# A change to a kernel

A Trainium2 kernel in raw Bass. Each change is traced through the code before it is run; then its result is given, and at the end why.

## The inputs

From the reference program:

~~~python
kernel_name = 'mk_pixart_resid_d4_seqx_r8_f18e18'
~~~

The reference program's inputs, by name, type and shape:

~~~text
x: float32 [4, 512, 128]
ctx_1024: float32 [4, 77, 128]
condB_pt: float32 [4]
condB_tau: float32 [4]
fside_BxS2_0: float32 [4, 77]
_lenS2: int32 [4]
L0_xcond_W_a: float32 [128, 128]
L0_xcond_W_c: float32 [128, 256]
L0_ffn_gw: float32 [128, 32]
L0_ffn_gb: float32 [32]
L0_ffn_w1: float32 [32, 128, 64]
L0_ffn_b1: float32 [32, 64]
L0_ffn_w3: float32 [32, 128, 64]
L0_ffn_b3: float32 [32, 64]
L0_ffn_w2: float32 [32, 64, 128]
L0_ffn_b2: float32 [32, 128]
L0_ffn_sw1: float32 [128, 128]
L0_ffn_sb1: float32 [128]
L0_ffn_sw3: float32 [128, 128]
L0_ffn_sb3: float32 [128]
L0_ffn_sw2: float32 [128, 128]
L0_ffn_sb2: float32 [128]
L1_xcond_Wq: float32 [128, 128]
L1_xcond_bq: float32 [128]
L1_xcond_Wk: float32 [128, 128]
L1_xcond_bk: float32 [128]
L1_xcond_Wv: float32 [128, 128]
L1_xcond_bv: float32 [128]
L1_xcond_Wo: float32 [128, 128]
L1_xcond_bo: float32 [128]
L1_ffn_router_w: float32 [8, 128]
L1_ffn_w1: float32 [8, 128, 512]
L1_ffn_w2: float32 [8, 512, 128]
L2_xcond_Wq: float32 [128, 128]
L2_xcond_bq: float32 [128]
L2_xcond_Wk: float32 [128, 128]
L2_xcond_bk: float32 [128]
L2_xcond_Wv: float32 [128, 128]
L2_xcond_bv: float32 [128]
L2_xcond_Wo: float32 [128, 128]
L2_xcond_bo: float32 [128]
L2_ffn_controller: float32 [128, 16, 4]
L2_ffn_f1: float32 [128, 16, 4, 64]
L2_ffn_f2: float32 [16, 4, 64, 128]
L2_ffn_bias: float32 [16, 4, 64]
L3_xcond_W_a: float32 [128, 128]
L3_xcond_W_c: float32 [128, 256]
L3_ffn_Wr: float32 [128, 8]
L3_ffn_br: float32 [8]
L3_ffn_ln_g: float32 [128]
L3_ffn_ln_b: float32 [128]
L3_ffn_W1: float32 [8, 128, 512]
L3_ffn_b1: float32 [8, 512]
L3_ffn_W2: float32 [8, 512, 128]
L3_ffn_b2: float32 [8, 128]
~~~

## The kernel

This version passes the check below. Parts that the changes do not touch are left out, as marked.

~~~python
import numpy as np
from contextlib import ExitStack
import concourse.bass as bass
from concourse import mybir
BATCH, SEQ, D, KEYS = 4, 512, 128, 77
P = 128
TPC = SEQ // P
NT = BATCH * TPC
E0, F0 = 32, 64
PAIRS = E0 // 2
E1, F1 = 8, 512
FC = F1 // P
HEADS, DK = 16, 8
ES, FS, GRP = 64, 64, 16
GPT = P // GRP
NG = NT * GPT
CHOICES = {1: 2, 3: 1}
SCATTERED = {1: 16 * TPC * CHOICES[1], 3: 16 * TPC * (CHOICES[1] + CHOICES[3])}
BLOCKS = {l: NT * k + E1 - 1 for l, k in CHOICES.items()}
GROUPS_OF_BLOCKS = {l: -(-b // 4) for l, b in BLOCKS.items()}
MAX_ROWS = 4 * max(GROUPS_OF_BLOCKS.values()) * P
# ... lines 22 to 27 stand in the diff
SMALL = [("ctxT", P, BK), ("pt", P, BATCH), ("tau", P, BATCH), ("delta", 1, BK)]
for _l in (0, 3):
    SMALL += [(f"waT{_l}", P, P), (f"wcT{_l}", P, 2 * P)]
for _l in (1, 2):
    SMALL += [(f"w{_n}T{_l}", P, P) for _n in "qkvo"]
    SMALL += [(f"b{_n}{_l}", P, 1) for _n in "qk"] + [(f"b{_n}{_l}", 1, P) for _n in "vo"]
SMALL += [("gw", P, E0), ("gb", 1, E0), ("b1_0", P, PAIRS), ("b3_0", P, PAIRS), ("b2_0", E0, P),
          ("sw1", P, P), ("sw3", P, P), ("sw2", P, P), ("sb1", P, 1), ("sb3", P, 1), ("sb2", P, 1),
          ("rwT", P, E1), ("ctrl", P, 2 * ES), ("bias2", P, ES // 2), ("wr", P, E1), ("br", 1, E1),
          ("b1_3", P, E1 * FC), ("lng", P, 1), ("lnb", P, 1)]
OFFSET, _at = {}, 0
for _n, _r, _c in SMALL:
    OFFSET[_n] = (_at, _r, _c)
    _at += _c
SMALL_COLS = _at
FIRST_COLS = OFFSET["waT3"][0]
WINDOW_ATT, GATED, HEADS_ATT, TOPK, CHOICE = range(5)
LAYERS = [(WINDOW_ATT, 0), (GATED, 0), (HEADS_ATT, 1), (TOPK, 1), (HEADS_ATT, 2), (CHOICE, 2),
          (WINDOW_ATT, 3), (TOPK, 3)]
CHOICE_AHEAD = 3
DVE_SCALED = {0, 4 * 3 + 2, 4 * 3 + 3, 4 * 4, 4 * 7, 4 * 7 + 1, 4 * 7 + 2, 4 * 7 + 3}
NORM_BUFFERS = 3
BUSY_LOAD, BUSY_NORM = 8, 9
VALUE_BANKS = {1: (5, 6, 2), 2: (0, 1, 2)}
TURN_AT, BACK_AT, GATES_AT = 2, 5, 12
ROUTE_AT, CHOOSE_STEPS = 4, 6
STEPS, BIAS_AT, SPREAD_RING = PAIRS + 1, 8, 8
A_BANKS, C_BANKS = (0, 1, 4), (2, 3, 5)
STRIPS, PER_STRIP = 4, HEADS // 4
PIECE = 103
PIECES = 3
KEYS_STRIP = PIECE * PIECES
ROUNDS = [[(0, 0), (1, 0), (2, 0)], [(3, 0), (0, 1), (1, 1)], [(2, 1), (3, 1), (0, 2)], [(1, 2), (2, 2), (3, 2)]]
SPLITS = 3
AUX = SPLITS * PER_STRIP + SPLITS
PREPS = [("KT", 1, 0), ("KT", 2, 0)] + [("aux", 0, c) for c in range(BATCH)]
PREP_AT = (0, 1, 8, 9, 10, 11)
VALUE_PREPS = {l: [("V", l, i) for i in range(PIECES)] for l in (1, 2)}
ROWS3 = BK + 4 * P + E1
def build(nc, x_in, small_in, lens_in, w13_in, w2_in, l1w1_in, l1w2_in, f1_in, f2_in, l3w1_in,
# ... lines 68 to 72 left out
    with ctx:
# ... lines 74 to 122 left out
        ones_b = sb("ones_b", [P, P], bf16)
# ... lines 124 to 220 left out
        gates_dram = [nc.dram_tensor(f"gates{c}", (E0, SEQ), f32).ap() for c in range(BATCH)]
# ... lines 222 to 225 left out
        BANKS = ctx.enter_context(nc.psum_tensor("banks", [P, 8, 512], f32))
        PS = [BANKS[:, i, :] for i in range(8)]
        bank_full = [sem(f"bank_full{i}") for i in range(8)]
        bank_free = [sem(f"bank_free{i}") for i in range(8)]
        SCORES_T, SCORES, SCORES_B, OUTS = "scoresT", "scores", "scoresB", "outs"
        GROUPS = {SCORES_T: (0, 1, 2), SCORES: (3, 4), SCORES_B: (0, 1), OUTS: (5, 6)}
        group_full = {g: sem(f"{g}_full") for g in GROUPS}
        group_free = {g: sem(f"{g}_free") for g in GROUPS}
        done_before = {1: 0, 3: BLOCKS[1] - GROUPS_OF_BLOCKS[1]}
        turn = {}
        fillings = {b: 0 for b in [*range(8), *GROUPS]}
        vacated = {}
        def claim(pe, bank, key):
            if bank in vacated:
                pe.wait_ge(*vacated[bank])
            fillings[bank] += 1
            vacated[bank] = (bank_free[bank], fillings[bank])
            turn[key] = (bank_full[bank], bank_free[bank], fillings[bank], PS[bank])
            return PS[bank]
        def claim_group(pe, group, key):
            for at in {vacated[b] for b in GROUPS[group] if b in vacated}:
                pe.wait_ge(*at)
            fillings[group] += 1
            for b in GROUPS[group]:
                vacated[b] = (group_free[group], fillings[group])
            turn[key] = (group_full[group], group_free[group], fillings[group], None)
        def full(eng, key):
            has, _, n, bank = turn[key]
            eng.wait_ge(has, n)
            return bank
        def drained(eng, key):
            _, left, n, _ = turn[key]
            eng.wait_ge(left, n)
        def chunk(c):
            return slice(c * SEQ, (c + 1) * SEQ)
        def tile_(t):
            return slice(t * P, (t + 1) * P)
        def normed_rows(n):
            return XR[:, n % BATCH] if layers[n // BATCH][0] in (TOPK, CHOICE) else XN[:, n % 2]
        def scaled_rows(n):
            return sem(f"ln_scaled{n // BATCH}"), TPC * (n % BATCH + 1)
        def group_of(c, k):
            return SCORES_B if c == 0 and k % 2 else SCORES
        block = ctx.enter_context(nc.Block())
        @block.tensor
# ... lines 271 to 278 stand in the diff
                last.then_inc(bank_full[7], 1)
            pe.wait_ge(sem("ident_ready"), 2)
            pe.wait_ge(sem("first_loaded"), 16)
            pe.wait_ge(sem("ones_ready"), 1)
            def window_prep(l, b):
                bank = claim(pe, b, ("Mk", l))
                mm(bank[:, 0:BK], small(f"waT{l}"), small("ctxT")).then_inc(bank_full[b], 1)
                bank = claim(pe, b + 1, ("Vw", l))
                for i in range(BATCH):
                    last = mm(bank[0:KEYS, tile_(i)], small("ctxT")[:, i * KEYS:(i + 1) * KEYS],
# ... lines 289 to 299 stand in the diff
                if what == "KT":
                    last = mm(bank[:, 0:BK], small(f"wkT{l}"), small("ctxT"))
                elif what == "V":
                    if l == 1 and i == 0:
                        pe.wait_ge(sem("ctx4_ready"), 1)
                        pe.wait_ge(sem("delta_ready"), 1)
                    bv = rows3[:, BK + (l + 1) * P:BK + (l + 2) * P]
                    mm(bank[0:PIECE, :].rearrange("p (c n) -> p c n", c=BATCH), ones_b[0:96, 0:PIECE],
                       bv.unsqueeze(1).to_broadcast([96, BATCH, P]), stop=False)
                    for c in range(BATCH):
                        last = mm(bank[0:PIECE, tile_(c)], ctx4[:, c, i * PIECE:(i + 1) * PIECE], small(f"wvT{l}"),
                                  start=False, stop=c == BATCH - 1)
                else:
                    if i == 0:
                        pe.wait_ge(sem("delta_ready"), 1)
                        pe.wait_ge(sem("masks_ready"), 1)
                    last = mm(bank[:, 0:PER_STRIP * KEYS], place3[:], rows3[:, i * KEYS:(i + 1) * KEYS].unsqueeze(1)
                              .to_broadcast([96, PER_STRIP, KEYS]))
                last.then_inc(bank_full[b], 1)
            def window_layer(s, l):
                def front(c):
                    n = 4 * s + c
                    if c or not s:
# ... lines 323 to 328 stand in the diff
                    for t in range(TPC):
                        last = mm(bank[:, t * KEYS:(t + 1) * KEYS], XNT[:, tile_(4 * c + t)],
                                  Mk[l][:, c * KEYS:(c + 1) * KEYS])
                    last.then_inc(bank_full[b], 1)
# ... lines 333 to 338 stand in the diff
                    last.then_inc(bank_full[b], 1)
# ... lines 340 to 345 stand in the diff
                    for t in range(TPC):
                        mm(bank[:, tile_(t)], eT[:, c % 2, tile_(t)], Vw[l][:, c, :], stop=False)
                        last = mm(bank[:, tile_(t)], XNT[:, tile_(4 * c + t)], small(f"wcT{l}")[:, P:2 * P],
                                  start=False)
                    last.then_inc(bank_full[b], 1)
                ahead = layers[s + 1:s + 2] == [(TOPK, 3)]
                logits, count = routing(s + 1, 3)
                gated_next = layers[s + 1:s + 2] == [(GATED, 0)]
                gate_logits, _ = gates(s + 1)
                front(0)
                if s == 0:
                    pe.wait_ge(sem("small_loaded"), 16)
                front(1)
                for i in range(1, BATCH + (3 if ahead else 1)):
                    c = i - 2
# ... lines 361 to 367 stand in the diff
                        logits(c)
# ... lines 369 to 375 stand in the diff
            def gates(s):
                def logits(c):
                    bank = claim(pe, 7, ("lg", s, c))
                    drained(pe, ("xt", 4 * s + c))
                    for t in range(TPC):
                        mm(bank[:, t * E0:(t + 1) * E0], XNT[:, tile_(4 * c + t)], small("gw"), stop=False)
                        last = mm(bank[:, t * E0:(t + 1) * E0], ones_row[:], small("gb"), start=False)
                    last.then_inc(bank_full[7], 1)
                def gatesT(c):
                    bank = claim(pe, 7, ("cwT", s, c))
                    pe.wait_ge(sem("cw_ready"), c + 1)
                    for t in range(TPC):
                        last = nc.tensor.transpose(bank[0:E0, tile_(t)], cw[:, c % 2, t, :], ident[:])
                    last.then_inc(bank_full[7], 1)
                return logits, gatesT
            def gated_back(c):
                bank = claim(pe, 7, ("ob", c))
                drained(pe, ("oT", c))
                for t in range(TPC):
                    last = nc.tensor.transpose(bank[:, tile_(t)], outT[:, tile_(t)], ident[:])
                last.then_inc(bank_full[7], 1)
            def gated_layer(s):
                logits, gatesT = gates(s)
                def up(c, k):
                    xc = XNT[:, chunk(c)]
                    i = k - 1
                    w1 = SLOT[0][:, i * P:(i + 1) * P] if k else small("sw1")
                    w3 = SLOT[0][:, 2048 + i * P:2048 + (i + 1) * P] if k else small("sw3")
                    r = (c * STEPS + k) % 3
                    mm(claim(pe, A_BANKS[r], ("A", c, k))[:], w1, xc).then_inc(bank_full[A_BANKS[r]], 1)
                    mm(claim(pe, C_BANKS[r], ("C", c, k))[:], w3, xc).then_inc(bank_full[C_BANKS[r]], 1)
                def down(c, k):
                    if k == 0:
                        claim(pe, 6, ("oT", c))
                        drained(pe, ("C", c, 0))
                    else:
                        pe.wait_ge(sem("h_ready"), c * PAIRS + k)
                    if c == 0 and k == 1:
                        pe.wait_ge(sem("w2_loaded"), 16)
                    w2 = SLOT[1][:, (k - 1) * P:k * P] if k else small("sw2")
                    last = mm(PS[6][:], w2, H1[:, (c * STEPS + k) % 2, :], start=k == 0, stop=k == PAIRS)
                    last.then_inc(sem("h_used"), 1) if k < PAIRS else last.then_inc(bank_full[6], 1)
                    if k == BIAS_AT:
                        drained(pe, ("cwT", s, c))
                        mm(PS[6][:], small("b2_0"), cwT[:, c % 2, :], start=False, stop=False)
                for c in range(BATCH):
                    for k in range(STEPS):
                        if c == 0 and k == 1:
                            gatesT(0)
                            pe.wait_ge(sem("w13_loaded"), 16)
                        up(c, k)
                        if k == BACK_AT and c:
                            gated_back(c - 1)
                        if c + 1 < BATCH:
                            if k == TURN_AT:
                                prep_xt(4 * s + c + 1)
                            if k == TURN_AT + 1:
                                logits(c + 1)
                            if k == GATES_AT:
                                gatesT(c + 1)
                        elif k == 12:
                            prep_xt(4 * (s + 1))
                        elif k == 13:
                            query(s + 1, layers[s + 1][1], 0)
                        if c + 1 == BATCH and k in PREP_AT:
                            heads_prep(PREPS[PREP_AT.index(k)])
                        if k:
                            down(c, k - 1)
                    down(c, PAIRS)
            def routing(s, l):
                w = CHOICES[l] * E1
                logits_bank, count_bank = (7, 7) if l == 1 else (6, 5)
                def logits(c):
                    n = 4 * s + c
                    if l == 1 and c == BATCH - 1:
                        prep_xt(n)
                    bank = claim(pe, logits_bank, ("rl", s, c))
                    if l == 3:
                        mm(bank[:, 0:TPC * E1].rearrange("p (t e) -> p t e", t=TPC), ones_b[0:96, :],
                           rows3[:, BK + 4 * P:ROWS3].unsqueeze(1).to_broadcast([96, TPC, E1]), stop=False)
                    drained(pe, ("xt", n))
                    for t in range(TPC):
                        last = mm(bank[:, t * E1:(t + 1) * E1], XNT[:, tile_(4 * c + t)],
                                  small("rwT" if l == 1 else "wr"), start=l == 1, stop=l == 1 or t == TPC - 1)
# ... lines 460 to 465 stand in the diff
                    for t in range(TPC):
                        one = ohb[:, t, 0:w]
                        if t + 1 < TPC:
                            mm(out_[:, t + 1:TPC, :], ones_b[:], one.unsqueeze(1).to_broadcast([P, TPC - 1 - t, w]),
                               start=False, stop=False, skip_group_check=True)
                        last = mm(bank[:, TPC * w:(TPC + 1) * w], ones_b[:], one, start=False,
                                  stop=t == TPC - 1, skip_group_check=True)
                    last.then_inc(bank_full[count_bank], 1)
                return logits, count
            def query(s, l, c):
                bank = claim(pe, 7, ("q", s, c))
                drained(pe, ("xt", 4 * s + c))
                mm(bank[:], small(f"wqT{l}"), XNT[:, chunk(c)]).then_inc(bank_full[7], 1)
            def strip(g, rows=32):
                return slice(32 * g, 32 * g + rows)
            def heads_layer(s, l):
                def scores(c, k):
                    group = group_of(c, k)
                    claim_group(pe, group, ("S", s, c, k))
                    b = GROUPS[group][0]
                    if k == 0:
                        drained(pe, ("q", s, c))
                        if c == 0:
                            pe.wait_ge(sem("kbd_ready"), 2)
                            drained(pe, PREPS[-1])
                    for i in range(2):
                        g = 2 * (k % 2) + i
                        mm(PS[b + i][:, 0:PER_STRIP * KEYS], onesm[strip(g, AUX), :],
                           auxw[strip(g, AUX), c, 0:PER_STRIP * KEYS], stop=False)
                    for i in range(2):
                        g = 2 * (k % 2) + i
                        last = mm(PS[b + i][:, 0:PER_STRIP * KEYS], qT[strip(g), c % 3, tile_(k // 2)],
                                  kbd[l][strip(g), c, 0:PER_STRIP * KEYS], start=False)
                    last.then_inc(group_full[group], 1)
                def maxT(c):
                    bank = claim(pe, 7, ("mT", s, c))
                    pe.wait_ge(sem(f"max_split{s}"), c + 1)
                    for t in range(TPC):
# ... lines 504 to 510 stand in the diff
                        piece = slice(p * PIECE, (p + 1) * PIECE)
                        mm(PS[i][0:PIECE, :], auxw[strip(g, AUX), c, piece], MT[strip(g, AUX), c % 2, :], stop=False)
                    for i, (g, p) in enumerate(ROUNDS[r]):
                        piece = slice(p * PIECE, (p + 1) * PIECE)
                        last = mm(PS[i][0:PIECE, :], kbd[l][strip(g), c, piece], qT[strip(g), c % 3, :], start=False)
                    last.then_inc(group_full[SCORES_T], 1)
                def values(c, r):
                    if r == 0:
                        claim_group(pe, OUTS, ("O", s, c))
                        if c == 0:
                            pe.wait_ge(sem("spread_ready"), 1)
                    drained(pe, ("ST", s, c, r))
                    k = (4 * c + r) % 2
                    for i, (g, p) in enumerate(ROUNDS[r]):
                        mm(PS[5][strip(g), :], vbd[l][:, p, c, 32 * g:32 * g + 32], PT[:, k, i, :],
                           start=p == 0, stop=p == PIECES - 1)
                    for q in range(TPC):
                        for i, (g, p) in enumerate(ROUNDS[r]):
                            last = mm(PS[6][strip(g), 0:P], ones_bd[:, p, q, :], PT[:, k, i, tile_(q)],
                                      start=p == 0 and q == 0, stop=p == PIECES - 1 and q == TPC - 1)
                    last.then_inc(sem(f"values_done{s}"), 1)
                def widen(c):
                    pe.wait_ge(sem(f"inv_ready{s}"), c + 1)
                    for q in range(TPC):
                        last = mm(PS[6][:, tile_(q)], spread[:, q, :], inv)
                    last.then_inc(sem(f"widened{s}"), 1)
                def project(c):
                    bank = claim(pe, 7, ("Y", s, c))
                    pe.wait_ge(sem(f"att_ready{s}"), c + 1)
                    bo = rows3[:, BK + (l - 1) * P:BK + l * P]
                    mm(bank.rearrange("p (t n) -> p t n", t=TPC), ones_b[0:96, :],
                       bo.unsqueeze(1).to_broadcast([96, TPC, P]), stop=False)
                    for t in range(TPC):
                        last = mm(bank[:, tile_(t)], attT[:, c % 2, tile_(t)], small(f"woT{l}"), start=False,
                                  stop=t == TPC - 1)
                    last.then_inc(bank_full[7], 1)
                ahead = layers[s + 1:s + 2] == [(TOPK, 1)]
                choice_next = layers[s + 1:s + 2] == [(CHOICE, 2)]
                logits, count = routing(s + 1, 1)
                after_gated = layers[s - 1][0] == GATED
                if after_gated:
                    scores(0, 0)
                    scores(0, 1)
                    gated_back(BATCH - 1)
                    scores(0, 2)
                    scores(0, 3)
                    prep_xt(4 * s + 1)
                    scores(0, 4)
                    scores(0, 5)
                    query(s, l, 1)
                    scores(0, 6)
                    scores(0, 7)
                    for key, b in zip(VALUE_PREPS[l][:2], VALUE_BANKS[l]):
                        heads_prep(key, b)
                    maxT(0)
                    heads_prep(VALUE_PREPS[l][2], VALUE_BANKS[l][2])
                else:
# ... lines 568 to 574 stand in the diff
                        window_prep(3, 5)
                    maxT(0)
                for c in range(BATCH):
                    more, after = c + 1 < BATCH, c + 2 < BATCH
                    turned = c and (ahead or choice_next and c <= CHOICE_AHEAD)
                    late = c == 0 and not after_gated
                    scoresT(c, 0)
                    if more and not late:
                        scores(c + 1, 0)
                    if c:
                        widen(c - 1)
                    if more and not late:
                        scores(c + 1, 1)
                    scoresT(c, 1)
                    if more and not late:
                        scores(c + 1, 2)
                    values(c, 0)
                    if c:
                        project(c - 1)
                    if more and not late:
                        scores(c + 1, 3)
                    if late:
                        prep_xt(4 * s + 1)
                    elif after:
                        prep_xt(4 * s + c + 2)
                    scoresT(c, 2)
                    if ahead and c >= 2:
                        count(c - 2)
# ... lines 603 to 608 stand in the diff
                    values(c, 1)
                    if late:
                        scores(c + 1, 2)
                        scores(c + 1, 3)
                    elif more:
                        scores(c + 1, 5)
                    if after and not late:
                        query(s, l, c + 2)
                    if more and not late:
                        scores(c + 1, 6)
                    scoresT(c, 3)
                    if late:
                        scores(c + 1, 4)
                        scores(c + 1, 5)
                    elif more:
                        scores(c + 1, 7)
                    values(c, 2)
                    if late:
                        scores(c + 1, 6)
# ... lines 628 to 634 stand in the diff
                        values(c, 3)
                        query(s, l, 2)
                    if more:
                        maxT(c + 1)
                    if not late:
                        values(c, 3)
                widen(BATCH - 1)
                if ahead:
                    count(BATCH - 2)
                project(BATCH - 1)
                if ahead:
                    for key, b in zip(VALUE_PREPS[2], VALUE_BANKS[2]):
                        heads_prep(key, b)
                    logits(BATCH - 1)
                    count(BATCH - 1)
            def topk_layer(s, l):
                def rows_in(g):
                    bank = claim(pe, 7, ("XB", s, g))
                    pe.wait_ge(sem(f"rows_loaded{s}_{g % 4}"), 16 * 4 * (g // 4 + 1))
                    for j in range(4):
                        last = nc.tensor.transpose(bank[:, tile_(j)], XB[:, g % 4, j, :], ident[:])
                    last.then_inc(bank_full[7], 1)
                def up(b):
                    bank = claim(pe, b % 4, ("HT", s, b))
                    if b % 4 == 0:
                        drained(pe, ("XB", s, b // 4))
                    pe.wait_ge(sem(f"up_copied{s}"), b + 1)
                    for f in range(FC):
                        last = mm(bank[:, tile_(f)], UPW[:, b % UP_RING, tile_(f)], XBT[:, b // 4 % 4, tile_(b % 4)])
                    last.then_inc(bank_full[b % 4], 1)
                def down(b):
                    k = 4 + b // 4 % 2
                    bank = claim(pe, k, ("Yd", s, b // 4)) if b % 4 == 0 else PS[k]
                    if l == 3:
                        pe.wait_ge(sem("relu_done"), FC * (b + 1))
                    else:
                        drained(pe, ("HT", s, b))
                    for f in range(FC):
                        last = mm(bank[:, tile_(b % 4)], HT[:, b % 4, tile_(f)],
                                  SLOT[3][:, bass.ds(columns[b] + f * P, P)], start=f == 0, stop=f == FC - 1)
# ... lines 675 to 684 stand in the diff
                        columns[b] = pe.value_load(offs[0:1, 0, b:b + 1], min_val=0, max_val=(E1 - 1) * F1)
                        up(b)
                    if b % 4 == 1 and b // 4 + 1 < GROUPS_OF_BLOCKS[l]:
                        rows_in(b // 4 + 1)
                    if b >= 2:
                        down(b - 2)
            def choice_layer(s):
                def front(c):
                    n = 4 * s + c
                    if c >= CHOICE_AHEAD:
                        prep_xt(n)
                    b = c % 2
                    bank = claim(pe, b, ("cl", c))
                    drained(pe, ("xt", n))
                    mm(bank[:], small("ctrl"), XNT[:, chunk(c)]).then_inc(bank_full[b], 1)
                def select(c):
                    bank = claim(pe, 2, ("pt", c))
                    pe.wait_ge(sem("perm_ready"), c + 1)
                    for t in range(TPC):
                        last = nc.tensor.transpose(bank[:, t * ES:(t + 1) * ES], PERM[0:ES, tile_(t)],
                                                   ident[0:ES, 0:ES])
                    last.then_inc(bank_full[2], 1)
                    for t in range(TPC):
                        b = 3 + t % 2
                        bank = claim(pe, b, ("sel", c, t))
                        if t < TPC - 1:
                            pe.wait_ge(sem("bd_ready"), c * (TPC - 1) + t + 1)
                        else:
                            drained(pe, ("pt", c))
                        mm(bank[:], XR[:, c, t, :], BD[:, t % 2, :, :].rearrange("p e g -> p (e g)"))\
                            .then_inc(bank_full[b], 1)
                front(0)
                for c in range(BATCH):
                    if c + 1 < BATCH:
                        front(c + 1)
                    select(c)
                pe.wait_ge(sem("f1_loaded"), 16)
# ... lines 722 to 724 left out
                def up(q):
                    b = q % 2
                    bank = claim(pe, b, ("cu", q))
                    for i in range(4):
                        for h in range(2):
                            e = 8 * q + 2 * i + h
                            last = mm(bank[h * FS:(h + 1) * FS, tile_(i)], SLOT[0][:, e * FS:(e + 1) * FS],
                                      SELT[:, e, :])
                    last.then_inc(bank_full[b], 1)
                def down(q):
# ... lines 735 to 737 left out
                    for i in range(4):
                        for h in range(2):
                            ins = mm(banks[h][:, tile_(i)],
# ... lines 741 to 744 left out
                for q in range(ES // 8):
                    up(q)
# ... lines 747 to 754 left out
                def rows(c, k):
# ... lines 756 to 762 left out
                def combine(c):
                    b = 2 + c % 2
                    bank = claim(pe, b, ("co", c))
                    pe.wait_ge(sem("pb_ready"), c + 1)
                    for k in range(4):
                        drained(pe, ("in", c, k))
                        for j in range(4):
                            last = mm(bank[32 * j:32 * j + 32, tile_(k)],
                                      XNT[:, c * SEQ + k * P + 32 * j:c * SEQ + k * P + 32 * j + 32],
                                      INTER[:, c % 2, k, tile_(j)])
                    last.then_inc(bank_full[b], 1)
                for c in range(BATCH):
                    for k in range(4):
                        rows(c, k)
                    if c:
                        combine(c - 1)
                if s + 1 < len(layers):
                    prep_xt(4 * (s + 1))
                combine(BATCH - 1)
            for s, (kind, l) in enumerate(layers):
                if kind == WINDOW_ATT:
                    window_layer(s, l)
                elif kind == GATED:
                    gated_layer(s)
                elif kind == HEADS_ATT:
                    heads_layer(s, l)
                elif kind == TOPK:
                    topk_layer(s, l)
                else:
                    choice_layer(s)
        @block.vector
        def _(dve):
            v = nc.vector
            counted = {}
            def mark(ins, name="dve_step"):
                ins.then_inc(sem(name), 1)
                counted[name] = counted.get(name, 0) + 1
                dve.wait_ge(sem(name), counted[name])
            def free(ins, key):
                _, left, n, _ = turn[key]
                ins.then_inc(left, 1)
                dve.wait_ge(left, n)
            mark(v.memset(ones_row[:], 1.0), "ones_ready")
            mark(v.memset(neghalf[:], -0.5), "neghalf_ready")
            def constants(step):
                if step == 0:
                    mark(v.memset(gs[:], -9.0))
                    mark(v.memset(me[:], -9.0))
                    mark(v.memset(r8[:], -9.0))
                    mark(v.memset(ones_b[:], 1.0))
                    mark(v.memset(rows3[:], 0.0))
                if step == 1:
                    mark(v.tensor_copy(region[:], region_i[:]))
                    mark(v.tensor_copy(step128[:], step_i[:]))
                    mark(v.tensor_copy(bidx[:], bidx_i[:]))
                    mark(v.tensor_copy(desc[:], desc_i[:]))
                    mark(v.tensor_scalar(tie[:], tie_i[:], 1e-6 / (GRP - 1), None, ALU.mult))
                    mark(v.tensor_scalar(tau_s[:], small("tau"), float(DK) ** -0.5, None, ALU.mult))
            norm_order = []
            def ln_stats(n, src):
                k = len(norm_order)
                if k >= NORM_BUFFERS:
                    before = norm_order[k - NORM_BUFFERS]
                    dve.wait_ge(*scaled_rows(before))
                    if layers[before // BATCH] == (TOPK, 3):
                        dve.wait_ge(sem("ln_again"), TPC * (before % BATCH + 1))
                norm_order.append(n)
                a = k % NORM_BUFFERS
                for t in range(TPC):
                    ins = v.bn_stats(stats[:, t, :], src(t))
                    ins.then_inc(sem("bn_done"), 1)
                counted["bn"] = counted.get("bn", 0) + TPC
                dve.wait_ge(sem("bn_done"), counted["bn"])
                for t in range(TPC):
                    v.bn_aggr(mv[:, a, t, :], stats[:, t, :]).then_inc(sem("bn_done"), 1)
                counted["bn"] += TPC
                dve.wait_ge(sem("bn_done"), counted["bn"])
                mark(v.tensor_scalar(veps[:, a, :], mv[:, a, :, 1], 1e-5, None, ALU.add), "var_ready")
            def combine(s, l, c, part=None):
                nk = CHOICES[l]
                for j in range(TPC * nk * c, TPC * nk * (c + 1)) if part is None else (TPC * nk * c + part,):
                    t, k = divmod(j, nk)
                    dve.wait_ge(sem(f"gathered_{j % RING}"), 16 * (j // RING + 1 + (NT * CHOICES[1] // RING if l == 3 else 0)))
                    mark(v.scalar_tensor_tensor(X[:, t, :], YG[:, j % RING, :], GA[:, t, k:k + 1], X[:, t, :],
                                                ALU.mult, ALU.add), f"combined{s}")
            def scale_ln(n):
                c = n % BATCH
                counted["rstd"] = counted.get("rstd", 0) + 1
                dve.wait_ge(sem("rstd_ready"), counted["rstd"])
                a = norm_order.index(n) % NORM_BUFFERS
                for t in range(TPC):
# ... lines 854 to 938 left out
            def window_layer(s, l):
# ... lines 940 to 967 left out
                gate_route, gate_choose, split = gates(s + 1)
# ... lines 969 to 1002 left out
            def gates(s):
# ... lines 1004 to 1075 left out
            def gated_layer(s):
                route, choose, split = gates(s)
# ... lines 1078 to 1119 left out
            def routing(s, l):
# ... lines 1121 to 1160 left out
                def finish(c):
# ... lines 1162 to 1169 left out
                    rows = slotf[:, 4 * c:4 * c + 4, 0:nk]
                    tmp = s0[:, :, 0:w]
                    tmp_k = tmp.rearrange("p t (k e) -> p t k e", k=nk)
                    if nk == 2:
                        mark(v.scalar_tensor_tensor(tmp, POSA[:, 4 * c:4 * c + 4, :], float(CAPACITY), chosen,
                                                    ALU.is_le, ALU.mult))
                        mark(v.tensor_reduce(rows, tmp_k, AX, ALU.add))
                        mark(v.tensor_tensor(GA[:, 4 * c:4 * c + 4, :], GA[:, 4 * c:4 * c + 4, :], rows, ALU.mult))
# ... lines 1178 to 1182 left out
                    mark(v.tensor_reduce(rows, tmp_k, AX, ALU.add))
                    mark(v.tensor_copy(slots_in[:, 4 * c:4 * c + 4, 0:nk], rows), f"slots_in_ready{s}")
# ... lines 1185 to 1187 left out
            def heads_layer(s, l):
# ... lines 1189 to 1202 left out
                def inverse(c):
                    dve.wait_ge(sem(f"values_done{s}"), 4 * (c + 1))
                    mark(v.reciprocal(inv, PS[6][:, 0:P]), f"inv_ready{s}")
                def normed(c):
# ... lines 1207 to 1210 left out
                    mark(v.tensor_tensor(attT[:, c % 2, :], PS[6], attU, ALU.mult), f"att_ready{s}")
# ... lines 1212 to 1305 left out
            def topk_layer(s, l):
# ... lines 1307 to 1343 left out
                def relu(b):
# ... lines 1345 to 1357 left out
                    dve.sem_inc(turn[("HT", s, b)][1], 1)
                def result(n):
# ... lines 1360 to 1365 left out
                    v.tensor_tensor(YB[:, g % 2, tile_(n % 4)], turn[("Yd", s, g)][3][:, tile_(n % 4)],
                                    b2wide[:, bass.ds(column, D)], ALU.add).then_inc(sem("result_done"), 1)
                    if n % 4 == 3 or n == BLOCKS[l] - 1:
                        dve.wait_ge(sem("result_done"), n + 1)
                        dve.sem_inc(turn[("Yd", s, g)][1], 1)
# ... lines 1371 to 1475 left out
        def _(act):
            a = nc.scalar
            def free(ins, key):
                ins.then_inc(turn[key][1], 1)
            def prep_xt(n):
                bank = full(act, ("xt", n))
                free(a.activation(XNT[:, chunk(n % BATCH)], bank[:], ACT.Copy), ("xt", n))
            act.wait_ge(sem("dist_ready"), 1)
            a.activation(gauss[:], gauss[:], ACT.Exp, scale=-1.0 / DEV_POW).then_inc(sem("gauss_ready"), 1)
            def window_layer(s, l):
# ... lines 1486 to 1493 left out
                def back(c):
# ... lines 1495 to 1501 left out
                if not s:
                    prep_xt(0)
                prep_xt(4 * s + 1)
                exps(0)
                for i in range(1, BATCH + (2 if ahead else 1)):
# ... lines 1507 to 1509 left out
                    if ahead and 0 <= c < BATCH:
                        prep_xt(4 * (s + 1) + c)
                    if i + 1 < BATCH and not ahead:
                        prep_xt(4 * s + i + 1)
                    if gated_next and i == 2:
                        prep_xt(4 * (s + 1))
                    if i < BATCH:
                        exps(i)
                    if i - 1 < BATCH:
                        back(i - 1)
                    if i + 1 < BATCH and ahead:
                        prep_xt(4 * s + i + 1)
# ... lines 1522 to 1528 left out
            def gated_layer(s):
# ... lines 1530 to 1541 left out
                for c in range(BATCH):
                    for i in range(PAIRS + 1):
# ... lines 1544 to 1546 left out
                        if c + 1 < BATCH:
                            if i == TURN_AT:
                                prep_xt(4 * s + c + 1)
                            if i == ROUTE_AT:
                                gate_exps(s, c + 1)
                        elif i == 12:
                            prep_xt(4 * (s + 1))
                        elif i == 13:
                            query(s + 1, layers[s + 1][1], 0)
                leave(BATCH - 1)
            def query(s, l, c):
                bank = full(act, ("q", s, c))
                free(a.activation(qT[:, c % 3, :], bank[:], ACT.Identity, bias=small(f"bq{l}")), ("q", s, c))
            def heads_layer(s, l):
# ... lines 1561 to 1571 left out
                def numerators(c):
# ... lines 1573 to 1575 left out
                    a.activation(attU, PS[5], ACT.Copy).then_inc(sem(f"num_out{s}"), 1)
# ... lines 1577 to 1582 left out
                if after_gated:
                    prep_xt(4 * s + 1)
                    query(s, l, 1)
                else:
                    prep_xt(4 * s)
                    query(s, l, 0)
                maxT(0)
                for c in range(BATCH):
                    more, after = c + 1 < BATCH, c + 2 < BATCH
                    turned = c and (ahead or choice_next and c <= CHOICE_AHEAD)
                    late = c == 0 and not after_gated
# ... lines 1594 to 1597 left out
                    if late:
                        prep_xt(4 * s + 1)
                    elif after:
                        prep_xt(4 * s + c + 2)
                    exps(c, 2)
                    if late:
                        query(s, l, 1)
                    elif after:
                        query(s, l, c + 2)
                    exps(c, 3)
                    if late:
                        prep_xt(4 * s + 2)
                    if turned:
                        prep_xt(4 * (s + 1) + c - 1)
                    if ahead and c:
                        route_exps(s + 1, c - 1)
                    if late:
                        query(s, l, 2)
# ... lines 1616 to 1618 left out
                if ahead:
                    prep_xt(4 * (s + 1) + BATCH - 1)
# ... lines 1621 to 1674 left out
            def choice_layer(s):
# ... lines 1676 to 1683 left out
                for c in range(BATCH):
                    if CHOICE_AHEAD <= c + 1 < BATCH:
                        prep_xt(4 * s + c + 1)
# ... lines 1687 to 1715 left out
                if s + 1 < len(layers):
                    prep_xt(4 * (s + 1))
# ... lines 1718 to 1729 left out
        def _(pool):
            g = nc.gpsimd
            counted = [0]
            def mark(ins):
                ins.then_inc(sem("pool_step"), 1)
                counted[0] += 1
                pool.wait_ge(sem("pool_step"), counted[0])
# ... lines 1737 to 1772 left out
            g.affine_select(out=ident[:], in_=ident[:], compare_op=ALU.not_equal, fill=1.0, base=0,
# ... lines 1774 to 1778 left out
            for m, w, n in ((gmask, GRP, GPT),):
                mark(g.memset(m[:], 1.0))
                mark(g.affine_select(out=m[:], in_=m[:], compare_op=ALU.is_ge, fill=0.0, base=0,
                                     pattern=[[-w, n]], channel_multiplier=1))
                mark(g.affine_select(out=m[:], in_=m[:], compare_op=ALU.is_ge, fill=0.0, base=w - 1,
                                     pattern=[[w, n]], channel_multiplier=-1))
            mark(g.memset(tri[:], 1.0))
            mark(g.affine_select(out=tri[:], in_=tri[:], compare_op=ALU.is_ge, fill=0.0, base=0,
                                 pattern=[[1, P]], channel_multiplier=-1))
            mark(g.memset(lt8[:], 1.0))
            mark(g.affine_select(out=lt8[:], in_=lt8[:], compare_op=ALU.is_gt, fill=0.0, base=0,
# ... lines 1790 to 1797 left out
            mark(g.affine_select(out=piecemask[:], in_=piecemask[:], compare_op=ALU.is_ge, fill=0.0, base=0,
                                 pattern=[[PIECE, PIECES], [-KEYS, PER_STRIP]], channel_multiplier=1))
            g.affine_select(out=piecemask[:], in_=piecemask[:], compare_op=ALU.is_ge, fill=0.0, base=KEYS - 1,
# ... lines 1801 to 1896 left out
        def _(sp):
# ... lines 1898 to 1926 left out
            def move_rows(s, l):
# ... lines 1928 to 1931 left out
                def load(g):
# ... lines 1933 to 1944 left out
                for g in range(min(4, n_groups)):
                    load(g)
                for g in range(n_groups):
# ... lines 1948 to 1952 left out
                    if g + 4 < n_groups:
                        load(g + 4)
# ... lines 1955 to 1977 left out
def layout(a):
# ... lines 1979 to 2015 left out
    def up(w):
# ... lines 2017 to 2019 left out
    return {
# ... lines 2021 to 2023 left out
        "w13": np.concatenate([up(a["L0_ffn_w1"]), up(a["L0_ffn_w3"])], axis=1),
        "w2": down(a["L0_ffn_w2"]),
        "l1w1": up(a["L1_ffn_w1"]), "l1w2": down(a["L1_ffn_w2"]),
        "f1": a["L2_ffn_f1"].reshape(D, ES * FS), "f2": down(a["L2_ffn_f2"]),
        "l3w1": up(a["L3_ffn_W1"]), "l3w2": down(a["L3_ffn_W2"]),
# ... lines 2029 to 2041 left out
~~~

## The check

Each version is built for the chip and then run in the instruction-level simulator with its race detector on. The run must end, and the outputs must be finite and agree with the reference within bounds. A version can fail by a data race, a semaphore race, a deadlock, NaN or inf, wrong values, a read of memory that it has not written, or a refusal by the build. The simulator fills memory that was never written with NaN and refuses most reads of bytes that still belong to an earlier tile.

## Change 1, to the kernel above

~~~diff
--- before.py
+++ after.py
@@ -22,6 +22,9 @@
 REGION = NT * P
 RING = 8
 UP_RING = 3
+UNREAD = {"query": 3, "scores": 3, "first": 4, "second": 6, "late": 18, "norm": 5}
+FILL = {"scores": 3, "turn": 4, "first turn": 8, "back": 3, "norm": 4, "gated norm": 30, "gates": 6, "first up": 14,
+        "count": (10, 18, 14, 12), "rows": 30, "load": 16}
 CAPACITY = max(1, int(1.25 * BATCH * SEQ / E1 * 2))
 WINDOW, DEV_POW = 16.0, 128.0
 BK = BATCH * KEYS
@@ -271,8 +274,13 @@
         def _(pe):
             def mm(out_, lhsT, rhs, start=True, stop=True, **kw):
                 return nc.tensor.matmul(out_, lhsT, rhs, start=start, stop=stop, **kw)
-            def prep_xt(n):
+            def fill(bank, n):
+                for i in range(n):
+                    mm(bank.rearrange("p (t n) -> p t n", t=TPC), ones_b[:],
+                       ones_b[:].unsqueeze(1).to_broadcast([P, TPC, P]))
+            def prep_xt(n, unread=0):
                 bank = claim(pe, 7, ("xt", n))
+                fill(bank, unread)
                 pe.wait_ge(*scaled_rows(n))
                 for t in range(TPC):
                     last = nc.tensor.transpose(bank[:, tile_(t)], normed_rows(n)[:, t, :], ident[:])
@@ -289,11 +297,9 @@
                               small(f"wcT{l}")[:, 0:P])
                 last.then_inc(bank_full[b + 1], 1)
             window_prep(0, 0)
-            def busy(n):
-                pe.wait_ge(*vacated[7])
-                for i in range(n):
-                    mm(PS[7].rearrange("p (t n) -> p t n", t=TPC), ones_b[:],
-                       ones_b[:].unsqueeze(1).to_broadcast([P, TPC, P]))
+            def busy(n, b=7):
+                pe.wait_ge(*vacated[b])
+                fill(PS[b], n)
             def heads_prep(key, b=7):
                 what, l, i = key
                 bank = claim(pe, b, key)
@@ -323,6 +329,8 @@
                         prep_xt(n)
                     b = c % 2
                     bank = claim(pe, b, ("sc", s, c))
+                    if s or c:
+                        fill(bank, FILL["scores"])
                     if c == 0:
                         drained(pe, ("Mk", l))
                     drained(pe, ("xt", n))
@@ -333,6 +341,7 @@
                 def turn_back(c):
                     b = 2 + c % 2
                     bank = claim(pe, b, ("eT", s, c))
+                    fill(bank, FILL["turn" if s or c else "first turn"])
                     pe.wait_ge(sem(f"probs_ready{s}"), c + 1)
                     for t in range(TPC):
                         last = nc.tensor.transpose(bank[0:KEYS, tile_(t)], sc[:, c % 2, t, :], ident[:])
@@ -340,6 +349,7 @@
                 def back(c):
                     b = 4 if ahead else 4 + c % 2
                     bank = claim(pe, b, ("pre", s, c))
+                    fill(bank, FILL["back"])
                     if c == 0:
                         drained(pe, ("Vw", l))
                     drained(pe, ("eT", s, c))
@@ -361,7 +371,7 @@
                     if i - 1 < BATCH:
                         turn_back(i - 1)
                     if ahead and 0 <= c < BATCH:
-                        prep_xt(4 * (s + 1) + c)
+                        prep_xt(4 * (s + 1) + c, FILL["norm"])
                     if i - 1 < BATCH:
                         back(i - 1)
                     if ahead and 0 <= c < BATCH:
@@ -369,7 +379,7 @@
                     if i + 1 < BATCH:
                         front(i + 1)
                     if gated_next and i == 2:
-                        prep_xt(4 * (s + 1))
+                        prep_xt(4 * (s + 1), FILL["gated norm"])
                         gate_logits(0)
                     if ahead and 0 <= c < BATCH:
                         count(c)
@@ -460,6 +470,8 @@
                     last.then_inc(bank_full[logits_bank], 1)
                 def count(c):
                     bank = claim(pe, count_bank, ("cum", s, c))
+                    if l == 3:
+                        fill(bank, FILL["count"][c])
                     pe.wait_ge(sem(f"onehot_ready{s}"), c + 1)
                     out_ = bank[:, 0:TPC * w].rearrange("p (t n) -> p t n", t=TPC)
                     mm(out_, tri[:], ohb[:, :, 0:w], stop=False, skip_group_check=True)
@@ -504,7 +516,11 @@
                         last = nc.tensor.transpose(bank.bitcast(bf16)[:, tile_(t)], mxs[:, t, :], identb[:])
                     last.then_inc(bank_full[7], 1)
                 def scoresT(c, r):
+                    if c == 0 and r == 1:
+                        busy(UNREAD["second"], 5)
                     claim_group(pe, SCORES_T, ("ST", s, c, r))
+                    if c == 0 and r == 0:
+                        fill(PS[0], UNREAD["first"])
                     if r == 0:
                         drained(pe, ("mT", s, c))
                     for i, (g, p) in enumerate(ROUNDS[r]):
@@ -568,7 +584,9 @@
                     pe.wait_ge(sem(f"combined{s - 1}"), TPC * CHOICES[1])
                     busy(BUSY_NORM)
                     prep_xt(4 * s)
+                    busy(UNREAD["query"], 5)
                     query(s, l, 0)
+                    busy(UNREAD["scores"], 5)
                     for k in range(8):
                         scores(0, k)
                     if len(layers) > 6:
@@ -603,6 +621,7 @@
                     if late:
                         query(s, l, 1)
                         scores(c + 1, 0)
+                        busy(UNREAD["late"])
                         scores(c + 1, 1)
                     elif more:
                         scores(c + 1, 4)
@@ -628,7 +647,7 @@
                         prep_xt(4 * s + 2)
                         scores(c + 1, 7)
                     if turned:
-                        prep_xt(4 * (s + 1) + c - 1)
+                        prep_xt(4 * (s + 1) + c - 1, UNREAD["norm"])
                     if ahead and c:
                         logits(c - 1)
                     if late:
@@ -675,10 +694,12 @@
                     last.then_inc(bank_full[k], 1) if b % 4 == 3 or b == BLOCKS[l] - 1 \
                         else last.then_inc(sem("down_done"), 1)
                 pe.wait_ge(sem(f"down_loaded{l}"), 16)
+                if l == 3:
+                    busy(FILL["rows"])
                 pe.wait_ge(sem(f"offsets_ready{s}"), 1)
                 columns = {}
                 pe.wait_ge(sem(f"scattered_{BATCH - 1}"), SCATTERED[l])
-                busy(BUSY_LOAD)
+                busy(FILL["load"] if l == 3 else BUSY_LOAD)
                 rows_in(0)
                 for b in range(BLOCKS[l] + 2):
                     if b < BLOCKS[l]:
~~~

### Trace

1. Hunks in order.
   - Constants: dicts `UNREAD` and `FILL`.
   - `fill(bank, n)` is new. It issues n matmuls of `ones_b` over all 512 columns of a bank. `prep_xt` gains `unread`, filling bank 7 after its claim.
   - `busy(n, b=7)` now waits on `vacated[b]` and fills `PS[b]`.
   - Window layer: fills in `front` (banks 0/1), `turn_back` (2/3), `back` (4 or 4/5), and counts passed to two `prep_xt` calls.
   - `count`: for l == 3, a fill of bank 5.
   - `scoresT`: for c == 0, a fill of `PS[0]` at r == 0 and `busy(6, 5)` before r == 1.
   - Heads layer, not after gated: `busy(3, 5)` and `busy(3, 5)` around `query`, and `busy(18)` on bank 7 before `scores(c + 1, 1)`. The `turned` `prep_xt` gets 5.
   - Top-k: `busy(30)` before the offsets wait and 16 in place of 8 for l == 3.

2. Legality of the filler. The output view is [128, 4, 128] fp32, which is 2048 bytes or one bank. The stationary operand `ones_b[:]` is [128, 128] bf16. The moving operand is its broadcast [128, 4, 128], or 512 columns. The removed `busy` body issued exactly this instruction on `PS[7]`. Every caller passes `PS[b]` or the return of `claim`, which is `PS[bank]`, so the shape is the same for every bank.

3. Does filler output contaminate the real result? Window matmuls use `start=True` by default. In `back`, the first matmul of tile t has start and the second has `start=False` on the same tile, so the second adds to the first's output. Transposes overwrite. PE matmuls start and complete in program order, as the Trainium skill says under its TensorE queue, so filler writes land first.

4. `count` deserves its own look: `last = mm(bank[:, TPC * w:(TPC + 1) * w], ones_b[:], one, start=False, ...)` never has start. With w = 8 for l == 3 this is columns 32 to 39, which the filler has just set to 128 with bits set. Would it add onto 128? Before it stands `mm(out_, tri[:], ohb[:, :, 0:w], stop=False, ...)` with start on, covering all 128 partitions. The skill's PSUM page gives the zero region as the whole 2 KiB bank on the written quadrants. Columns 32 to 39 therefore have clear bits and the t = 0 matmul overwrites. The value is right.

5. Fills after a claim: `claim` waits on `vacated[bank]` before returning, and the reader waits on `bank_full`, incremented only by the real `last`. Filler carries no `then_inc`, so semaphore values do not move. In `scoresT`, `claim_group` waits for banks 0, 1 and 2 before `fill(PS[0], 4)`, and the next matmul on `PS[0][0:PIECE, :]` has start. FILL["count"][c] is indexed 0 to 3 for four chunks, so no index runs out.

6. `busy` without a claim, bank 5, layer s = 4 (l = 2). Is the key present, and is the bank drained? Top-k l = 1 has 16*2+7 = 39 blocks and 10 groups; group 9 uses bank 4 + 1 = 5. For l == 1 its free is the increment on ACT's copy of the bank into `YB`, in `results(g)` for g == 9. So the two early `busy(3, 5)` calls write only after every read. `window_prep(3, 5)` later claims bank 5 against the same vacated value and writes with start on the same queue.

7. `busy(6, 5)` before `scoresT(0, 1)`. For s = 4 the last holder of bank 5 is ("Mk", 3). The wait previously came at `values(0, 0)` through `claim_group(pe, OUTS, ...)`; it now comes one `scoresT` earlier. Could the drain of Mk depend on `scoresT(0, 1)`? That needs the draining engine to do `exps(0, 1)` first. The printed ACT stretch from `prep_xt(4 * s)` through `maxT(0)` to the loop shows no such drain, and lines 1594 to 1597 are left out. If DVE drains it, nothing PE issues between the new wait and the old one is visibly its input. For l = 1 the holder is ("V", 1, 0); `scoresT(0, 0)` already waits for the third V on bank 2. The drain lines themselves are not printed, and no cycle is visible.

8. `busy(18)` on bank 7: the last claim is ("q", s, 1), and `scores(1, 0)` has just done `drained(pe, ("q", s, c))`. That wait is already met. `busy(30)` in top-k l = 3 follows ("xt", 31), drained inside `logits(3)`. Closed by `drained(pe, ("xt", n))`.

9. First read of `ones_b`. It is written in `constants(0)` by `mark(v.memset(ones_b[:], 1.0))` on `dve_step`. PE's `pe.wait_ge(sem("ones_ready"), 1)` covers `ones_row` only. The new first reader is `front(1)` of layer 0, since `if s or c:` skips chunk 0. Before it, `prep_xt(1)` waits for `ln_scaled0` >= 8, and `claim` of bank 1 waits for the Vw drain. Whether the DVE memset precedes either increment depends on where `constants(0)` is called, in lines 940 to 1002, left out. Chunk 1 is not in `DVE_SCALED`, but its variance comes from DVE `ln_stats(1)`, whose steps follow any earlier `mark` in program order. The order is therefore possible through that chain but unproven here. The guard that leaves only chunk 0 unfilled matches a memset finished between chunks 0 and 1, though it proves nothing alone.

10. `turn_back(0)` with 8 fills and `back(0)` come after `front(1)` on PE, so they inherit whatever orders that read. `prep_xt(4, 30)` claims bank 7, waits for its drain, then fills; the later `wait_ge(*scaled_rows(n))` is unchanged.

11. Weighing. Written bits and semaphore counts close on printed lines; bank ownership also rests on drain lines that are left out. The riskiest new access is the layer-0 read of `ones_b` in `front(1)`; the wait offered for it is `pe.wait_ge(*scaled_rows(n))` for chunk 1, through unprinted DVE order. Failing that, a data race would come first. An earlier wait for Mk 3 is a smaller hang risk. No printed line shows a fault, so a pass is the forecast, with that reservation.

Verdict before the run: it passes the check (chance of passing: 70 in 100).

### Result

The version read memory that it had not written, or went out of bounds.

~~~text
RuntimeError: Attempt to read data for sbuf tensor ones_b (id: 44) accessed memory that's uninitialized
~~~

## Trying a fix

Step 9 found this: the uninitialized `ones_b` in the message is the tensor its early PE fillers read, while `pe.wait_ge(sem("ones_ready"), 1)` covers only `ones_row`. The repair must publish a completed `ones_b` memset before any filler, leaving no later rewrite that could race.

~~~diff
--- before.py
+++ after.py
@@ -288,5 +288,5 @@
             pe.wait_ge(sem("ident_ready"), 2)
             pe.wait_ge(sem("first_loaded"), 16)
-            pe.wait_ge(sem("ones_ready"), 1)
+            pe.wait_ge(sem("ones_ready"), 2)
             def window_prep(l, b):
                 bank = claim(pe, b, ("Mk", l))
@@ -825,4 +825,5 @@
                 dve.wait_ge(left, n)
             mark(v.memset(ones_row[:], 1.0), "ones_ready")
+            mark(v.memset(ones_b[:], 1.0), "ones_ready")
             mark(v.memset(neghalf[:], -0.5), "neghalf_ready")
             def constants(step):
@@ -831,5 +832,4 @@
                     mark(v.memset(me[:], -9.0))
                     mark(v.memset(r8[:], -9.0))
-                    mark(v.memset(ones_b[:], 1.0))
                     mark(v.memset(rows3[:], 0.0))
                 if step == 1:
~~~

PE waits for both DVE memsets before `window_prep(0, 0)`, so every filler reads a complete `ones_b`. The second increment follows the first through `mark`, so an unprinted wait for 1 stays safe. With the memset gone from `constants(0)`, `dve_step` counts fall by one, which `counted` tracks; only an unprinted fixed count would suffer. The earlier bank 5 wait in layer 4 remains a smaller hidden risk, so a pass is likely. Chance of passing: 85 in 100.

The patched version passed the check.

The run confirms that no read of unwritten `ones_b` remains and that earlier bank 5 waits did not hang; the patched version was not run on a chip. The patch cures the fault and keeps every filler. It orders slightly more than the fillers need: PE's wait for 2 also holds `window_prep(0, 0)`, which reads no `ones_b`, and DVE waits out that memset before `neghalf`. The three edits were not tested separately.

## Why change 1 failed

The rule is the checker's: a matmul may not read an operand that was never written. Before the change the first printed PE reader of `ones_b` was the "V" prep in the heads layer, after the gated layer's waits on `cw_ready`; likely that lateness protected it. On a chip (not run) the score matmuls, which use `start=True`, would by the skill's PSUM page overwrite the filler's products in the columns that they write.

The trace in hindsight. Step 9 found the right buffer, writer and reader, then let them go: "The order is therefore possible through that chain but unproven here." The chain through `ln_stats(1)` helps only if `constants(0)` is called before it, which is the very point to be shown. The step then read intent into the chunk 0 guard, though it conceded that this proves nothing.

The printed code did show that no printed PE wait counts the `ones_b` memset itself: it increments only `dve_step`, on which no printed PE line waits. The old readers all came after layer 0, so the passing kernel gave no evidence for so early a read. Step 11 ranked this access first but named a data race, not an unwritten read, as its failure. The position of the `constants(0)` call is not printed, so the outcome could not be proved beforehand. Steps 4, 6 and 8 hold, and the patched version's pass agrees with them; step 10 inherits step 9's open order.

To carry over. When filler work reuses a constant earlier than any existing reader, find what orders that constant's own write before the new read, be it a semaphore on the write or a chain through later work whose every link is shown; a similarly named semaphore such as `ones_ready` may count another buffer. Discarded results do not excuse the read from the unwritten-memory check.
